# Start-up of the attention phase: separate staging for every projection weight piece, new load order, low-part splits shared between two engines

A Trainium2 kernel in raw Bass, reviewed for correctness before it was run.

## The reference

~~~python
import numpy as np
import jax
import jax.numpy as jnp
def _softmax(x, axis=-1):
    return jax.nn.softmax(x, axis=axis)
def _gelu(x):
    return jax.nn.gelu(x, approximate=True)
def _silu(x):
    return jax.nn.silu(x)
def _sigmoid(x):
    return jax.nn.sigmoid(x)
def _layernorm(x, axis=-1, eps=1e-05):
    m = jnp.mean(x, axis=axis, keepdims=True)
    v = jnp.var(x, axis=axis, keepdims=True)
    return (x - m) / jnp.sqrt(v + eps)
def _scatter_add(tgt, idx, src, axis=0):
    return tgt.at[idx].add(src)
def _segment_sum(src, seg, n):
    return jax.ops.segment_sum(src, seg, n)
kernel_name = 'mk_flamingo_gated_d1_seqx_r4_3154fa'
def setup_inputs(seed: int=0):
    np.random.seed(seed)
    _w = jnp.asarray
    def _rec_inputs():
        import jax
        import jax.numpy as jnp
        _rk = jax.random.key(seed)
        x = -0.0005146 + 1 * jax.random.normal(jax.random.fold_in(_rk, 1), (16, 256, 256), jnp.float32)
        _lenS = 256 - jax.random.randint(jax.random.fold_in(_rk, 7), (16,), 0, max(1, 256 // 4) + 1, jnp.int32)
        _lenS2 = 77 - jax.random.randint(jax.random.fold_in(_rk, 8), (16,), 0, max(1, 77 // 4) + 1, jnp.int32)
        _ctx_1024P = jax.random.normal(jax.random.fold_in(_rk, 11), (16, 16, 256), jnp.float32)
        _ctx_1024c = jax.random.dirichlet(jax.random.fold_in(_rk, 511), 0.3 * jnp.ones((16,), jnp.float32), (16, 77))
        _ctx_1024t = jnp.einsum('bsk,bkd->bsd', _ctx_1024c, _ctx_1024P)
        _ctx_1024t = _ctx_1024t * jax.lax.rsqrt(jnp.mean(jnp.square(_ctx_1024t)) + 1e-12) * 0.953939
        ctx_1024 = -0.000392918 + 0.999932 * (_ctx_1024t + 0.3 * jax.random.normal(jax.random.fold_in(_rk, 611), (16, 77, 256), jnp.float32))
        _g = jax.random.normal(jax.random.fold_in(_rk, 9001), (2, 1), jnp.float32)
        _g = jnp.sign(_g) * jnp.maximum(jnp.abs(_g), 1.0) + (_g == 0) * 1.0
        g_xattn = _g[0]
        g_ffn = _g[1]
        return (x, ctx_1024, g_xattn, g_ffn)
    x, ctx_1024, g_xattn, g_ffn = _rec_inputs()
    def _L0_xattn_setup():
        import jax, jax.numpy as jnp
        import numpy as np
        DIM = 256
        DIM_HEAD = 64
        HEADS = 16
        INNER = DIM_HEAD * HEADS
        EPS = 1e-05
        def layer_norm(x, g, b):
            m = jnp.mean(x, axis=-1, keepdims=True)
            v = jnp.mean(jnp.square(x - m), axis=-1, keepdims=True)
            return (x - m) * jax.lax.rsqrt(v + EPS) * g + b
        key = jax.random.key(seed)
        ks = jax.random.split(key, 8)
        B, N_IMG, N_LAT = (4, 1024, 128)
        std = 1.0 / np.sqrt(DIM)
        return {'image_embeds': jax.random.normal(ks[0], (B, N_IMG, DIM), dtype=jnp.float32), 'latents': jax.random.normal(ks[1], (B, N_LAT, DIM), dtype=jnp.float32), 'ln1_g': jnp.ones((DIM,), jnp.float32), 'ln1_b': jnp.zeros((DIM,), jnp.float32), 'ln2_g': jnp.ones((DIM,), jnp.float32), 'ln2_b': jnp.zeros((DIM,), jnp.float32), 'Wq': jax.random.normal(ks[2], (DIM, INNER), dtype=jnp.float32) * std, 'Wkv': jax.random.normal(ks[3], (DIM, 2 * INNER), dtype=jnp.float32) * std, 'Wo': jax.random.normal(ks[4], (INNER, DIM), dtype=jnp.float32) * std}
    _L0_xattn_all = _L0_xattn_setup()
    _L0_xattn_in = {k: v for k, v in _L0_xattn_all.items() if k in ('ln1_g', 'ln1_b', 'ln2_g', 'ln2_b', 'Wq', 'Wkv', 'Wo')}
    del _L0_xattn_all
    def _L0_ffn_setup():
        import jax, jax.numpy as jnp
        import numpy as np
        B, S, H, I, E, TOPK, KS = (4, 1024, 256, 128, 16, 2, 3)
        key = jax.random.key(seed)
        ks = jax.random.split(key, 9)
        sc = 0.02
        return {'hidden_states': jax.random.normal(ks[0], (B, S, H), dtype=jnp.float32), 'router_w': jax.random.normal(ks[1], (H, E), dtype=jnp.float32) * sc, 'router_bias': jnp.zeros((E,), dtype=jnp.float32), 'expert_gate_w': jax.random.normal(ks[2], (E - 1, H, I), dtype=jnp.float32) * sc, 'expert_up_w': jax.random.normal(ks[3], (E - 1, H, I), dtype=jnp.float32) * sc, 'expert_down_w': jax.random.normal(ks[4], (E - 1, I, H), dtype=jnp.float32) * sc, 'conv_w': jax.random.normal(ks[5], (I, H, KS), dtype=jnp.float32) * sc, 'shared_up_w': jax.random.normal(ks[6], (H, I), dtype=jnp.float32) * sc, 'shared_down_w': jax.random.normal(ks[7], (I, H), dtype=jnp.float32) * sc}
    _L0_ffn_all = _L0_ffn_setup()
    _L0_ffn_in = {k: v for k, v in _L0_ffn_all.items() if k in ('router_w', 'router_bias', 'expert_gate_w', 'expert_up_w', 'expert_down_w', 'conv_w', 'shared_up_w', 'shared_down_w')}
    del _L0_ffn_all
    return {'x': x, 'ctx_1024': ctx_1024, 'g_xattn': g_xattn, 'g_ffn': g_ffn, 'L0_xattn_ln1_g': _L0_xattn_in['ln1_g'], 'L0_xattn_ln1_b': _L0_xattn_in['ln1_b'], 'L0_xattn_ln2_g': _L0_xattn_in['ln2_g'], 'L0_xattn_ln2_b': _L0_xattn_in['ln2_b'], 'L0_xattn_Wq': _L0_xattn_in['Wq'], 'L0_xattn_Wkv': _L0_xattn_in['Wkv'], 'L0_xattn_Wo': _L0_xattn_in['Wo'], 'L0_ffn_router_w': _L0_ffn_in['router_w'], 'L0_ffn_router_bias': _L0_ffn_in['router_bias'], 'L0_ffn_expert_gate_w': _L0_ffn_in['expert_gate_w'], 'L0_ffn_expert_up_w': _L0_ffn_in['expert_up_w'], 'L0_ffn_expert_down_w': _L0_ffn_in['expert_down_w'], 'L0_ffn_conv_w': _L0_ffn_in['conv_w'], 'L0_ffn_shared_up_w': _L0_ffn_in['shared_up_w'], 'L0_ffn_shared_down_w': _L0_ffn_in['shared_down_w']}
def reference(x, ctx_1024, g_xattn, g_ffn, L0_xattn_ln1_g, L0_xattn_ln1_b, L0_xattn_ln2_g, L0_xattn_ln2_b, L0_xattn_Wq, L0_xattn_Wkv, L0_xattn_Wo, L0_ffn_router_w, L0_ffn_router_bias, L0_ffn_expert_gate_w, L0_ffn_expert_up_w, L0_ffn_expert_down_w, L0_ffn_conv_w, L0_ffn_shared_up_w, L0_ffn_shared_down_w):
    import jax
    import jax.numpy as jnp
    def _L0_xattn_ref(image_embeds, latents, ln1_g, ln1_b, ln2_g, ln2_b, Wq, Wkv, Wo):
        import jax, jax.numpy as jnp
        import numpy as np
        DIM = 256
        DIM_HEAD = 64
        HEADS = 16
        INNER = DIM_HEAD * HEADS
        EPS = 1e-05
        def layer_norm(x, g, b):
            m = jnp.mean(x, axis=-1, keepdims=True)
            v = jnp.mean(jnp.square(x - m), axis=-1, keepdims=True)
            return (x - m) * jax.lax.rsqrt(v + EPS) * g + b
        B, S_lat, _ = latents.shape
        x = layer_norm(image_embeds, ln1_g, ln1_b)
        l = layer_norm(latents, ln2_g, ln2_b)
        q = l @ Wq
        kv_in = jnp.concatenate([x, l], axis=1)
        kv = kv_in @ Wkv
        k, v = jnp.split(kv, 2, axis=-1)
        def to_heads(t):
            return t.reshape(t.shape[0], t.shape[1], HEADS, DIM_HEAD).transpose(0, 2, 1, 3)
        q, k, v = (to_heads(q), to_heads(k), to_heads(v))
        scale = 1.0 / np.sqrt(np.sqrt(DIM_HEAD))
        w = jnp.einsum('bhqd,bhkd->bhqk', q * scale, k * scale)
        w = jax.nn.softmax(w.astype(jnp.float32), axis=-1).astype(q.dtype)
        out = jnp.einsum('bhqk,bhkd->bhqd', w, v)
        out = out.transpose(0, 2, 1, 3).reshape(B, S_lat, INNER)
        return out @ Wo
    def _L0_ffn_ref(hidden_states, router_w, router_bias, expert_gate_w, expert_up_w, expert_down_w, conv_w, shared_up_w, shared_down_w):
        import jax, jax.numpy as jnp
        import numpy as np
        B, S, H, I, E, TOPK, KS = (4, 1024, 256, 128, 16, 2, 3)
        b, s, h = hidden_states.shape
        flat = hidden_states.reshape(b * s, h)
        logits = (flat @ router_w).astype(jnp.float32) + router_bias
        probs = jax.nn.softmax(logits, axis=-1)
        top_w, top_i = jax.lax.top_k(probs, TOPK)
        norm_w = top_w / (jnp.sum(top_w, axis=-1, keepdims=True) + 1e-06)
        norm_w = norm_w.astype(hidden_states.dtype)
        combine = jnp.sum(jax.nn.one_hot(top_i, E, dtype=norm_w.dtype) * norm_w[..., None], axis=1)
        routed = combine[:, E - 1:E] * flat
        for e in range(E - 1):
            y = jax.nn.silu(flat @ expert_gate_w[e]) * (flat @ expert_up_w[e]) @ expert_down_w[e]
            routed = routed + combine[:, e:e + 1] * y
        routed = routed.reshape(b, s, h)
        x_ncw = jnp.transpose(hidden_states, (0, 2, 1))
        gate = jax.lax.conv_general_dilated(x_ncw, conv_w, window_strides=(1,), padding=[(KS - 1, 0)], dimension_numbers=('NCW', 'OIW', 'NCW'))
        gate = jnp.transpose(gate, (0, 2, 1))
        shared = jax.nn.silu(gate) * (hidden_states @ shared_up_w) @ shared_down_w
        return shared + routed
    x = x + jnp.tanh(g_xattn[0]) * _L0_xattn_ref(ctx_1024, _layernorm(x, axis=-1), L0_xattn_ln1_g, L0_xattn_ln1_b, L0_xattn_ln2_g, L0_xattn_ln2_b, L0_xattn_Wq, L0_xattn_Wkv, L0_xattn_Wo)
    x = x + jnp.tanh(g_ffn[0]) * _L0_ffn_ref(_layernorm(x, axis=-1), L0_ffn_router_w, L0_ffn_router_bias, L0_ffn_expert_gate_w, L0_ffn_expert_up_w, L0_ffn_expert_down_w, L0_ffn_conv_w, L0_ffn_shared_up_w, L0_ffn_shared_down_w)
    return x
_drawn_inputs = setup_inputs
def setup_inputs(seed=0):
    import zlib
    import numpy as np
    out = dict(_drawn_inputs(seed))
    spreads = {'L0_xattn_ln1_g': (1.0, 0.2),
     'L0_xattn_ln1_b': (0.0, 0.1),
     'L0_xattn_ln2_g': (1.0, 0.2),
     'L0_xattn_ln2_b': (0.0, 0.1),
     'L0_ffn_router_bias': (0.0, 0.1)}
    factors = {'L0_ffn_expert_gate_w': 7.412,
     'L0_ffn_expert_up_w': 7.301,
     'L0_ffn_expert_down_w': 7.325,
     'L0_ffn_conv_w': 2.875,
     'L0_ffn_shared_up_w': 2.791,
     'L0_ffn_shared_down_w': 2.795}
    for name, (base, spread) in spreads.items():
        noise = np.random.default_rng([zlib.crc32(name.encode()), seed]).standard_normal(out[name].shape)
        drawn = base * np.exp(spread * noise) if base else spread * noise
        out[name] = jnp.asarray(drawn.astype(out[name].dtype))
    for name, factor in factors.items():
        out[name] = (out[name] * factor).astype(out[name].dtype)
    return out
~~~

## The kernel before

This version passed the check below.

Parts that the change does not touch are left out, as marked.

~~~python
from contextlib import ExitStack
from collections import namedtuple
import concourse.bass as bass
from concourse import mybir
F32 = mybir.dt.float32
F32R = mybir.dt.float32r
ACT = mybir.ActivationFunctionType
ALU = mybir.AluOpType
AX = mybir.AxisListType
P = 128
HALF = P // 2
NOWHERE = 1e9
def group(**parts):
    return namedtuple("Group", list(parts))(**parts)
def build(nc, x, ctx_in, g_xattn, g_ffn, ln1_g, ln1_b, ln2_g, ln2_b, Wq, Wkv, Wo,
          router_w, router_bias, gate_w, up_w, down_w, conv_w, sh_up, sh_down, out):
    B, SQ, D = x.shape
    SC = ctx_in.shape[1]
    INNER = Wq.shape[1]
    DH = HALF
    H = INNER // DH
    PAIRS = H // 2
    KD = D // P
    QT = SQ // P
    NT = B * QT
    SKV = SQ + SC
    SKVE = SKV + SKV % 2
    KT = [(i * P, min(P, SKV - i * P)) for i in range((SKV + P - 1) // P)]
    NKT = len(KT)
    EPS = 1e-5
    SCALE = 1.0 / float(DH) ** 0.5
    assert NKT == 3 and KD == 2 and QT == 2
    with ExitStack() as keep:
        X = keep.enter_context(nc.sbuf_tensor("X", [P, NT, D], F32))
        ident = keep.enter_context(nc.sbuf_tensor("ident", [P, P], F32))
        tanh_g = keep.enter_context(nc.sbuf_tensor("tanh_g", [P, 2], F32))
        E = router_w.shape[1]
        TILES = (2 * B * SQ + E * (P - 1)) // P
        TILES += TILES % 2
        slots_x = nc.dram_tensor("slots_x", (TILES * P, D + 2), F32, kind="Internal").ap()
        routed_y = nc.dram_tensor("routed_y", (2 * B * SQ + TILES * P, D), F32, kind="Internal").ap()
# ... lines 42 to 63 left out
def routing_state(nc, keep, s):
    B, D, SQ, KD, QT, NT, E = (s[n] for n in "B D SQ KD QT NT E".split())
    U32 = mybir.dt.uint32
    def sb(name, shape, dt=F32):
        return keep.enter_context(nc.sbuf_tensor(name, shape, dt))
    def sem(name):
        return keep.enter_context(nc.semaphore(name))
    I, KS_ = s["sh_up"].shape[1], s["conv_w"].shape[2]
    assert I == P and NT * E == 512
    return group(
        I=I, KS_=KS_,
# ... lines 75 to 88 left out
def experts(nc, c, X, ident, tanh_g, kept, att, gate_w, up_w, down_w, slots_x, routed_y, out, s):
    B, SQ, D, KD, QT, NT, EPS, E, TILES = (
        s[n] for n in "B SQ D KD QT NT EPS E TILES".split())
    NE = gate_w.shape[0]
    I, KS_ = kept.I, kept.KS_
    PAD = KS_ - 1
    U32 = mybir.dt.uint32
    I32 = mybir.dt.int32
    def sb(name, shape, dt=F32):
        return c.enter_context(nc.sbuf_tensor(name, shape, dt))
    def sem(name):
        return c.enter_context(nc.semaphore(name))
# ... lines 101 to 155 left out
    EARLY = 9
    LAST = TILES + 3
    WEIGHED = QT * (B - 2)
# ... lines 159 to 189 left out
    ORDER = plan()
# ... lines 191 to 198 left out
    def sync(sp, attend):
        sp.wait_ge(att.pj_full, att.fills)
        for k in range(KD):
            rows = slice(k * P, (k + 1) * P)
            sp.dma_start(w_gu[:, :, k, 0, :], gate_w[:, rows, :].rearrange("e p i -> p e i")).then_inc(exp_in, 16)
            sp.dma_start(w_gu[:, :, k, 1, :], up_w[:, rows, :].rearrange("e p i -> p e i")).then_inc(exp_in, 16)
        sp.dma_start(w_dn[:], down_w.rearrange("e i d -> i e d")).then_inc(exp_in, 16)
        def load(i):
# ... lines 207 to 254 left out
    def scalar(act, attend):
        parts = [0]
        def shared(i):
            on = live(i, 3, B)
            if on[0]:
# ... lines 260 to 264 left out
                nc.scalar.activation(hT[:, i % 2, :, PAD:PAD + SQ],
                                     pts[:].rearrange("p (k t) -> p k t", k=KD), ACT.Copy).then_inc(hT_ready, 1)
            if on[1]:
                m = i - 1
# ... lines 269 to 277 left out
        def tile(i):
# ... lines 279 to 285 left out
            if on[2]:
                m = i - 2
                act.wait_ge(heT_full, m + 1)
                if m >= 2:
                    act.wait_ge(ey_full, m - 1)
                nc.scalar.activation(heT[:, m % 2, :], ph, ACT.Copy).then_inc(heT_ready, 1)
            if on[3]:
                m = i - 3
                act.wait_ge(ey_full, m + 1)
                if m >= 4:
                    act.wait_ge(ys_out[m % 4], 16 * (m // 4))
                nc.scalar.activation(ys[:, m % 4, :], py, ACT.Copy).then_inc(ey_ready, 1)
        follow(attend, {"shared": shared, "weights": weights, "tile": tile})
    def vector(dve, attend):
        tt, ts = nc.vector.tensor_tensor, nc.vector.tensor_scalar
        steps, parts = [0], [0]
        def then(ins):
            steps[0] += 1
            ins.then_inc(weigh, 1)
            dve.wait_ge(weigh, steps[0])
        def rows(b):
            if b >= 2:
                dve.wait_ge(t_full, b - 1)
# ... lines 309 to 342 left out
        def weights(tl):
# ... lines 344 to 348 left out
            tt(e2[:, tl], kept.best[:, tl, 1], kept.best[:, tl, 0], ALU.subtract)
            tt(ex[:, tl, :], kept.logits[:, tl, :], over_e(kept.best[:, tl, 0]), ALU.subtract).then_inc(ex_ready, 1)
            then(ts(w_id[:, tl, :], kept.choice[:, tl, :], float(E - 1), None, ALU.is_equal))
            dve.wait_ge(route_exp, 2 * parts[0])
# ... lines 353 to 394 left out
    def tensor(pe, attend):
        for i, free in enumerate(att.pj_free):
            last = max(n for n in range(att.fills) if n % len(att.pj) == i)
            pe.wait_ge(free, last // len(att.pj) + 2)
        def shared(i):
            on = live(i, 3, B)
# ... lines 401 to 483 left out
def attention(nc, c, X, ident, tanh_g, kept, x, ctx_in, g_xattn, g_ffn, ln1_g, ln1_b, ln2_g, ln2_b,
              Wq, Wkv, Wo, router_w, router_bias, conv_w, sh_up, sh_down, slots_x, s):
    B, SQ, D, SC, INNER, DH, H, PAIRS, KD, QT, SKV, SKVE, KT, NKT, EPS, SCALE, NT, E, TILES = (
        s[n] for n in "B SQ D SC INNER DH H PAIRS KD QT SKV SKVE KT NKT EPS SCALE NT E TILES".split())
    N = B * PAIRS
    UNROLL = 2 * PAIRS
    LAG_S, LAG_T, LAG_AV, LAG_Y = 1, 2, 3, 3
    V_STEPS = {0: 0, 1: 1, 2: 2, 4: 3, 5: 4, 6: 5}
    CLEARED = 8
# ... lines 493 to 495 left out
    NE = E - 1
    L_STEPS = {4: 0, 5: 1}
    def sb(name, shape, dt=F32):
        return c.enter_context(nc.sbuf_tensor(name, shape, dt))
    def sem(name):
        return c.enter_context(nc.semaphore(name))
    def banks(name, n):
        return [c.enter_context(nc.psum_tensor(f"{name}{i}", [P, 512], F32)) for i in range(n)]
    stage = sb("stage", [P, 2, INNER])
    gb = sb("gb", [P, 4, KD])
    neg_half = sb("neg_half", [P, 4])
    eps = sb("eps", [P, 4])
    carrier = sb("carrier", [P, 1])
    zeros = sb("zeros", [P, D + 2])
    ctx_t = sb("ctx_t", [P, D])
    z = sb("z", [P, QT + 1, D])
    stats = sb("stats", [P, QT + 1, 6])
    mv = sb("mv", [P, 2, QT + 1, 2])
    rstd = sb("rstd", [P, 2, QT + 1])
    lT32 = sb("lT32", [P, KD, SKVE])
    lT = sb("lT", [P, 2, 2, KD, SKVE], F32R)
    K_hl = sb("K_hl", [P, 2, 2, SKVE], F32R)
    Q_hl = sb("Q_hl", [P, 2, 2, SQ], F32R)
    V = sb("V", [P, NKT, INNER])
    neg_max = sb("neg_max", [P, 2, 4])
    sums = sb("sums", [P, 2, 4])
    inv_sum = sb("inv_sum", [P, 2, 4])
    probs = sb("probs", [P, 2, 4, SKVE])
    PT = sb("PT", [P, 2, NKT, 2 * SQ])
    OT_hl = sb("OT_hl", [P, 2, 2, SQ], F32R)
    conv_raw = stage[:, 0, 0:D * kept.KS_].rearrange("p (d k) -> p d k", k=kept.KS_)
    h_stats = sb("h_stats", [P, QT, 6])
    h_now = sb("h_now", [P, QT, 2])
    h_scale = sb("h_scale", [P, QT])
    h_consts = sb("h_consts", [P, 2, QT])
    h_send = sb("h_send", [P, 2, QT, D + 2])
    h_turned = sb("h_turned", [P, KD, SQ])
    logit = sb("logit", [P, QT, E])
    top = sb("top", [P, QT, 8])
    index = sb("index", [P, QT, 8], U32)
    hot = sb("hot", [P, 2, QT, 2, E])
    picks = sb("picks", [P, 2, QT, E])
    seen = sb("seen", [P, 2, 3, E])
    pages = sb("pages", [P, 2, E])
    room = sb("room", [P, E])
    base = sb("base", [P, E])
# ... lines 542 to 548 left out
    pool_route = sb("pool_route", [P, 1])
    with ExitStack() as weights:
        wq = weights.enter_context(nc.sbuf_tensor("wq", [P, 2, KD, INNER], F32R))
        wkv = weights.enter_context(nc.sbuf_tensor("wkv", [P, 2, KD, 2 * INNER], F32R))
        wo = weights.enter_context(nc.sbuf_tensor("wo", [P, 2, PAIRS, D], F32R))
    pj = banks("pj", 2)
    st = [c.enter_context(nc.psum_tensor(f"st{i}", [P, 2, 512], F32)) for i in range(2)]
    ov = banks("ov", 1)[0]
    yb = banks("yb", 1)[0]
    x_in = sem("x_in")
    x_rest = sem("x_rest")
    ctx_loaded = sem("ctx_loaded")
    ctx_used = sem("ctx_used")
    ln_in = sem("ln_in")
    gate_in = sem("gate_in")
    w_in = [sem("w_in0"), sem("w_in1")]
    wo_in = [sem("wo_in0"), sem("wo_in1")]
    wo_hi = sem("wo_hi")
    wo_split = sem("wo_split")
    w_hi = sem("w_hi")
    w_lo = sem("w_lo")
    consts = sem("consts")
    tables = sem("tables")
    gates = sem("gates")
    zeros_set = sem("zeros_set")
    slots_clear = sem("slots_clear")
    ln_dve = sem("ln_dve")
    ln_rstd = sem("ln_rstd")
    ln_chain = sem("ln_chain")
    rows_ready = sem("rows_ready")
    lt_ready = sem("lt_ready")
    pj_full = sem("pj_full")
    pj_free = [sem(f"pj_free{i}") for i in range(len(pj))]
    q_hi = sem("q_hi")
    k_hi = sem("k_hi")
    st_full = sem("st_full")
    maxed = sem("maxed")
# ... lines 586 to 609 left out
    STATS, VAR, ROWS, TURN, LOGITS, PICK, RANK, PAGES, SLOTS, SECOND = 13, 14, 16, 17, 19, 22, 22, 23, 26, 27
    route_in = {f: sem(f"route_in{f}") for f in (STATS, LOGITS, PICK, PAGES, SLOTS, SECOND)}
    CHAIN = {STATS: 1, LOGITS: 1, PICK: 6, PAGES: 7, SLOTS: 7, SECOND: 1}
    def fills(n):
# ... lines 614 to 617 left out
        if p in V_STEPS and b < B:
            order.append(("V", len(V_STEPS) * b + V_STEPS[p]))
        if p in L_STEPS and b + 1 < B:
            order.append(("L", KD * (b + 1) + L_STEPS[p]))
# ... lines 622 to 625 left out
    for n in range(N):
        for kind, i in fills(n):
            number[kind, i] = total
            total += 1
            in_loop += UNROLL <= n < 2 * UNROLL
    assert in_loop % (2 * len(pj)) == 0
    def filled(kind, per, bb, off):
        size, a_batch = len(pj), in_loop // 2
# ... lines 634 to 671 left out
    H_COLS = ov[:, SQ:2 * SQ]
    LOGIT_COLS = ov[:, SQ:SQ + QT * E]
    RANK_COLS = ov[:, SQ:SQ + QT * E]
    COUNT_COLS = ov[:, SQ + QT * E:SQ + QT * E + E]
    RANKS, COUNTS = ranks[:, 0:QT, :], ranks[:, QT, :]
# ... lines 677 to 799 left out
    def route_pool(pool, bb, u, has):
        at = phase(bb, u, has, VAR)
        if at:
# ... lines 803 to 807 left out
            pool.tensor_tensor(h_scale[:], h_scale[:], h_consts[:, 1], ALU.pow
                               ).then_inc(h_std, 1)
        for i, f in enumerate((SLOTS, SECOND)):
            at = phase(bb, u, has, f)
            if not at:
# ... lines 813 to 821 left out
    def route_scalar(act, bb, u, has):
        for k in range(KD):
            at = phase(bb, u, has, TURN + k)
            if at:
                j, v = at
                act.wait_ge(h_full, KD * j + k + 1)
                nc.scalar.activation(h_turned[:, k, :], H_COLS, ACT.Copy).then_inc(h_read, 1)
    def route_tensor(pe, bb, u, has):
        for k in range(KD):
# ... lines 831 to 847 left out
                                            kept.w_rt[:, k, :], start=(k == 0), stop=(k == KD - 1))
            last.then_inc(logits_full, 1)
        at = phase(bb, u, has, RANK)
        if at:
            j, v = at
            pe.wait_ge(picks_ready, j + 1)
            nc.tensor.matmul(RANK_COLS, kept.all_ones[:], seen[:, v, 0:2, :].rearrange("p a e -> p (a e)"),
                             start=True, stop=False)
            nc.tensor.matmul(RANK_COLS, kept.tri[:], picks[:, v].rearrange("p t e -> p (t e)"),
                             start=False, stop=True)
            nc.tensor.matmul(COUNT_COLS, kept.all_ones[:], seen[:, v, 2, :], start=True, stop=True
                             ).then_inc(rank_full, 1)
    def sync(sp):
        sp.dma_start(ctx_t[0:SC, :], ctx_in[0]).then_inc(ctx_loaded, 16)
        rows = x.rearrange("b (q p) d -> p (b q) d", p=P)
        first = slice(0, 2 * QT)
        sp.dma_start(X[:, first, :], rows[:, first, :]).then_inc(x_in, 16)
        for i, v in enumerate((ln1_g, ln1_b, ln2_g, ln2_b)):
            sp.dma_start(gb[:, i, :], v.rearrange("(k p) -> p k", p=P),
                         allow_slow_non_contiguous=True).then_inc(ln_in, 16)
        pieces = [(Wq, k, 0) for k in range(KD)] + [(Wkv, k, n) for n in range(2) for k in range(KD)]
        for i, (w, k, n) in enumerate(pieces):
            if i == 2:
                sp.wait_ge(ctx_used, 1)
                sp.dma_start(ctx_t[0:SC, :], ctx_in[1]).then_inc(ctx_loaded, 16)
            if i >= 2:
                sp.wait_ge(w_lo, i - 1)
            sp.dma_start(stage[:, i % 2, :], w[k * P:(k + 1) * P, n * INNER:(n + 1) * INNER]
                         ).then_inc(w_in[i % 2], 16)
        for i in range(2):
            sp.wait_ge(w_lo, len(pieces) - 1 + i)
            sp.dma_start(wo_stage(i), Wo.rearrange("(q p) d -> p q d", p=P)[:, wo_half(i), :]
                         ).then_inc(wo_in[i], 16)
        sp.wait_ge(zeros_set, 3)
        def step(bb, u, has):
            b = bb + u // PAIRS
            if isinstance(bb, int) and bb == 0 and 1 <= u <= 3:
                part = slice(u * B // 4 * QT if u > 1 else 2 * QT, (u + 1) * B // 4 * QT)
                sp.dma_start(X[:, part, :], rows[:, part, :]).then_inc(x_rest, 16)
            if isinstance(bb, int) and bb == 0 and u < TILES // CLEARED:
                sp.dma_start(slots_x[u * CLEARED * P:(u + 1) * CLEARED * P, :].rearrange("(c p) d -> p c d", p=P),
                             zeros[:].unsqueeze(1).to_broadcast([P, CLEARED, D + 2])).then_inc(slots_clear, 16)
            if isinstance(bb, int) and bb == 0 and u == 4:
                sp.wait_ge(wo_split, 2)
                sp.dma_start(conv_raw, conv_w).then_inc(kept.conv_in, 16)
                sp.dma_start(kept.w_su[:], sh_up.rearrange("(k p) i -> p k i", p=P)).then_inc(kept.misc_in, 16)
# ... lines 894 to 896 left out
            if u % PAIRS == 6 and exists(b + 2):
                sp.wait_ge(ctx_used, b + 2)
                sp.dma_start(ctx_t[0:SC, :], ctx_in[bass.ds(b + 2, 1)].rearrange("a s d -> (a s) d")
                             ).then_inc(ctx_loaded, 16)
        return pipeline(sp, step)
    def gpsimd(pool):
# ... lines 903 to 921 left out
        def step(bb, u, has):
            b, p = bb + u // PAIRS, u % PAIRS
            if isinstance(bb, int) and bb == 0 and u == 0:
                route_tables()
            if isinstance(bb, int) and bb == 0 and u == UNROLL - 1:
                pool.wait_ge(slots_clear, 16 * TILES // CLEARED)
            if isinstance(bb, int) and bb == 0 and u == 2:
                for i in range(2):
                    pool.wait_ge(wo_hi, i + 1)
                    pool.tensor_tensor(wo[:, 1, wo_half(i), :], wo_stage(i), wo[:, 0, wo_half(i), :].bitcast(F32),
                                       ALU.subtract).then_inc(wo_split, 1)
            if has(LAG_S):
                m, v = PAIRS * bb + u - LAG_S, (u - LAG_S) % 2
                pool.wait_ge(inv_ready, m + 1)
                pool.tensor_tensor(probs[:, v, 0, 0:SKV], probs[:, v, 0, 0:SKV],
                                   inv_sum[:, v, 0:1].to_broadcast([P, SKV]), ALU.mult).then_inc(normed, 1)
                for i in range(1, 4):
                    pool.tensor_scalar(probs[:, v, i, 0:SKV], probs[:, v, i, 0:SKV],
                                       inv_sum[:, v, i:i + 1], None, ALU.mult).then_inc(normed, 1)
            if p < 2 and exists(b + 1) and exists(b):
# ... lines 942 to 949 left out
            pool.memset(pages[:].rearrange("p a e -> p (a e)"), 0.0).then_inc(kept.route_consts, 1)
            pool.memset(room[:], 0.0).then_inc(kept.route_consts, 1)
            pool.memset(base[:], 0.0).then_inc(kept.route_consts, 1)
            pool.memset(pool_route[:], 0.0).then_inc(pool_steps, 1)
            pool.iota(kept.e_iota[:], [[1, E]], base=0, channel_multiplier=0,
                      allow_small_or_imprecise_dtypes=True).then_inc(kept.route_consts, 1)
            pool.iota(kept.row_id[:], [[P, NT]], base=0, channel_multiplier=1,
                      allow_small_or_imprecise_dtypes=True).then_inc(kept.route_consts, 1)
            pool.iota(kept.own_row[:], [[P, TILES]], base=2 * NT * P, channel_multiplier=1,
                      allow_small_or_imprecise_dtypes=True).then_inc(kept.route_consts, 1)
            pool.wait_ge(kept.route_consts, 11)
            pool.affine_select(out=kept.tri[:], in_=kept.tri[:], compare_op=ALU.is_gt, fill=0.0, base=0,
                               pattern=[[1, P]], channel_multiplier=-1).then_inc(kept.route_consts, 1)
        inv_std(0, 0, QT + 1)
        inv_std(0, 1, QT)
        return pipeline(pool, step)
    def scalar(act):
        act.dma_start(tanh_g[:, 0:1], g_xattn.partition_broadcast(P)).then_inc(gate_in, 16)
        act.dma_start(tanh_g[:, 1:2], g_ffn.partition_broadcast(P)).then_inc(gate_in, 16)
        hi = [wq[:, 0, k, :] for k in range(KD)] + \
             [wkv[:, 0, k, n * INNER:(n + 1) * INNER] for n in range(2) for k in range(KD)]
        for i, w in enumerate(hi):
            act.wait_ge(w_in[i % 2], 16 * (i // 2 + 1))
            nc.scalar.activation(w, stage[:, i % 2, :], ACT.Copy).then_inc(w_hi, 1)
        act.wait_ge(gate_in, 32)
        nc.scalar.activation(tanh_g[:], tanh_g[:], ACT.Tanh).then_inc(gates, 1)
        def step(bb, u, has):
            p, r = u % PAIRS, u % 2
            copy = nc.scalar.activation
            if has(LAG_S):
                m, v = PAIRS * bb + u - LAG_S, (u - LAG_S) % 2
                for i in range(4):
                    act.wait_ge(maxed, 2 * m + i // 2 + 1)
                    nc.scalar.activation(probs[:, v, i, 0:SKV], st_bank(i)[:, 0:SKV], ACT.Exp,
                                         bias=neg_max[:, v, i:i + 1],
                                         accum_out=sums[:, v, i:i + 1]).then_inc(exped, 1)
            if has(LAG_AV):
                m, v = PAIRS * bb + u - LAG_AV, (u - LAG_AV) % 2
                act.wait_ge(ov_full, m + 1)
                if known(m - 1):
                    act.wait_ge(y_full, m - 1)
                copy(OT_hl[:, v, 0, :], ov[:, 0:SQ], ACT.Copy).then_inc(ot_hi, 1)
            if has(0):
                n, bank, _, _ = filled("Q", PAIRS, bb, u)
                act.wait_ge(pj_full, n + 1)
                copy(Q_hl[:, r, 0, :], bank[:, 0:SQ], ACT.Copy, scale=SCALE).then_inc(q_hi, 1)
            if isinstance(bb, int) and bb == 0 and u == 2:
                for i in range(2):
                    act.wait_ge(wo_in[i], 16)
                    copy(wo[:, 0, wo_half(i), :], wo_stage(i), ACT.Copy).then_inc(wo_hi, 1)
            if has(0):
                n, bank, _, _ = filled("K", PAIRS, bb, u)
                act.wait_ge(pj_full, n + 1)
                copy(K_hl[:, r, 0, :], bank[:, 0:SKVE], ACT.Copy).then_inc(k_hi, 1)
            if p in V_STEPS and has(0):
                kt, half = V_STEPS[p] % NKT, V_STEPS[p] // NKT
                kn = KT[kt][1]
                n, bank, free, _ = filled("V", len(V_STEPS), bb, len(V_STEPS) * (u // PAIRS) + V_STEPS[p])
                act.wait_ge(pj_full, n + 1)
                copy(V[0:kn, kt, half * 512:(half + 1) * 512], bank[0:kn, :], ACT.Copy).then_inc(free, 1)
            if has(LAG_T):
                m, v = PAIRS * bb + u - LAG_T, (u - LAG_T) % 2
                kn = KT[2][1]
                act.wait_ge(pt_full, NKT * m + 3)
                copy(PT[0:kn, v, 2, :], st_bank(2)[0:kn, :], ACT.Copy).then_inc(pt_hi, 1)
            if isinstance(bb, int) and bb == 0 and 6 <= u < 6 + kept.KS_:
                act.wait_ge(cv_full, u - 5)
                copy(kept.w_cv[:, u - 6], H_COLS.rearrange("p (k i) -> p k i", k=KD), ACT.Copy
                     ).then_inc(kept.cv_ready, 1)
            route_scalar(act, bb, u, has)
        return pipeline(act, step)
    def vector(dve):
        tt = nc.vector.tensor_tensor
        for bank in pj_free:
            dve.sem_inc(bank, 1)
        dve.wait_ge(tables, 1)
        def layer_norm(j, part):
            src = [X[:, bass.ds(QT * j + t, 1), :].rearrange("p a d -> p (a d)") for t in range(QT)]
            C = 2 + KD
            if part == 0:
                dve.wait_ge(ctx_loaded, 16 * (j + 1))
                if isinstance(j, int) and j == 2:
                    dve.wait_ge(x_rest, 16 * 3)
                for t in range(QT):
                    nc.vector.bn_stats(stats[:, t, :], src[t])
                nc.vector.bn_stats(stats[0:SC, QT, :], ctx_t[0:SC, :]).then_inc(ln_chain, 1)
                dve.wait_ge(ln_chain, C * j + 1)
                nc.vector.memset(carrier[:], 0.0)
                for t in range(QT):
                    nc.vector.bn_aggr(mv[:, 0, t, :], stats[:, t, :])
                nc.vector.bn_aggr(mv[0:SC, 0, QT, :], stats[0:SC, QT, :]).then_inc(ln_dve, 1)
            if part == 1:
                dve.wait_ge(ln_rstd, 4 * j + 2)
                for t in range(QT):
                    nc.vector.tensor_scalar(z[:, t, :], src[t], mv[:, 0, t, 0:1], rstd[:, 0, t:t + 1],
                                            ALU.subtract, ALU.mult)
                nc.vector.tensor_scalar(z[0:SC, QT, :], ctx_t[0:SC, :], mv[0:SC, 0, QT, 0:1],
                                        rstd[0:SC, 0, QT:QT + 1], ALU.subtract, ALU.mult).then_inc(ctx_used, 1)
                dve.wait_ge(ctx_used, j + 1)
                for t in range(QT):
                    last = nc.vector.bn_stats(stats[:, t, :], z[:, t, :])
# ... lines 1051 to 1055 left out
                last.then_inc(ln_dve, 1)
            if part == 2:
                dve.wait_ge(ln_rstd, 4 * j + 4)
                for t in range(QT):
                    last = nc.vector.tensor_scalar(z[:, t, :], z[:, t, :], mv[:, 1, t, 0:1],
                                                   rstd[:, 1, t:t + 1], ALU.subtract, ALU.mult)
                last.then_inc(rows_ready, 1)
        def transposed(bb, j_off, k):
            n, bank, free, _ = filled("L", KD, bb, KD * j_off + k)
            dve.wait_ge(pj_full, n + 1)
            nc.vector.tensor_scalar(lT32[:, k, 0:SQ], bank[:, 0:SQ], gb[:, 2, k:k + 1],
                                    gb[:, 3, k:k + 1], ALU.mult, ALU.add)
            nc.vector.tensor_scalar(lT32[:, k, SQ:SKV], bank[:, SQ:SKV], gb[:, 0, k:k + 1],
                                    gb[:, 1, k:k + 1], ALU.mult, ALU.add).then_inc(free, 1)
        def split_rows(bb, j_off, k, v):
            _, _, free, value = filled("L", KD, bb, KD * j_off + k)
            dve.wait_ge(free, value + 1)
            nc.vector.tensor_copy(lT[:, v, 0, k, :], lT32[:, k, :]).then_inc(ln_chain, 1)
            dve.wait_ge(ln_chain, (2 + KD) * (bb + j_off) + 3 + k)
            tt(lT[:, v, 1, k, :], lT32[:, k, :], lT[:, v, 0, k, :].bitcast(F32), ALU.subtract).then_inc(lt_ready, 1)
        dve.wait_ge(x_in, 16)
        dve.wait_ge(ln_in, 16 * 4)
        for part in range(3):
            layer_norm(0, part)
        lo = [(wq, k, 0) for k in range(KD)] + [(wkv, k, n) for n in range(2) for k in range(KD)]
        def split_weights(pieces):
            for i in pieces:
                w, k, n = lo[i]
                dve.wait_ge(w_hi, i + 1)
                cols = slice(n * INNER, (n + 1) * INNER)
                tt(w[:, 1, k, cols], stage[:, i % 2, :], w[:, 0, k, cols].bitcast(F32), ALU.subtract).then_inc(w_lo, 1)
        split_weights(range(2))
        for k in range(KD):
            transposed(0, 0, k)
            split_rows(0, 0, k, 0)
        split_weights(range(2, 3 * KD))
        dve.wait_ge(gates, 1)
        def step(bb, u, has):
            b, p, r = bb + u // PAIRS, u % PAIRS, u % 2
            done = PAIRS - 1 + LAG_Y
            if (u - done - 1) % PAIRS == 0 and has(LAG_Y + 1):
                j = bb + (u - done - 1) // PAIRS
                dve.wait_ge(y_full, PAIRS * (j + 1))
                for t in range(QT):
                    row = X[:, bass.ds(QT * j + t, 1), :].rearrange("p a d -> p (a d)")
                    last = nc.vector.scalar_tensor_tensor(row, yb[:, t * D:(t + 1) * D], tanh_g[:, 0:1], row,
                                                          ALU.mult, ALU.add)
                last.then_inc(y_read, 1)
            if has(LAG_S):
                m, v = PAIRS * bb + u - LAG_S, (u - LAG_S) % 2
                for i in range(2):
# ... lines 1107 to 1109 left out
            if exists(b + 1) and exists(b) and p < 3:
                layer_norm(b + 1, p)
            if isinstance(bb, int) and bb == 0 and u == 12:
                dve.wait_ge(kept.route_consts, 12)
                dve.wait_ge(kept.misc_in, 16 * 4)
# ... lines 1115 to 1119 left out
            if has(LAG_AV):
                m, v = PAIRS * bb + u - LAG_AV, (u - LAG_AV) % 2
                dve.wait_ge(ot_hi, m + 1)
                tt(OT_hl[:, v, 1, :], ov[:, 0:SQ], OT_hl[:, v, 0, :].bitcast(F32), ALU.subtract
                   ).then_inc(ot_lo, 1)
            if has(0):
                _, bank, free, _ = filled("Q", PAIRS, bb, u)
                dve.wait_ge(q_hi, PAIRS * bb + u + 1)
                nc.vector.scalar_tensor_tensor(Q_hl[:, r, 1, :], bank[:, 0:SQ], SCALE,
                                               Q_hl[:, r, 0, :].bitcast(F32), ALU.mult, ALU.subtract
                                               ).then_inc(free, 1)
                _, bank, free, _ = filled("K", PAIRS, bb, u)
                dve.wait_ge(k_hi, PAIRS * bb + u + 1)
                tt(K_hl[:, r, 1, :], bank[:, 0:SKVE], K_hl[:, r, 0, :].bitcast(F32), ALU.subtract
                   ).then_inc(free, 1)
            next_rows = p in L_STEPS and exists(b + 1) and exists(b)
            if has(LAG_T):
                m, v = PAIRS * bb + u - LAG_T, (u - LAG_T) % 2
                for kt in range(2):
                    dve.wait_ge(pt_full, NKT * m + kt + 1)
                    nc.vector.tensor_copy(PT[:, v, kt, :], st_bank(kt)).then_inc(pt_lo, 1)
            if next_rows:
                transposed(bb, u // PAIRS + 1, L_STEPS[p])
# ... lines 1143 to 1145 left out
    def tensor(pe):
        mm = nc.tensor.matmul
        def split3(out, lhs, rhs):
            for k in range(KD):
                for i, (a, r) in enumerate(((0, 0), (0, 1), (1, 0))):
                    last = mm(out, lhs(a, k), rhs(r, k), start=(k == 0 and i == 0),
                              stop=(k == KD - 1 and i == 2))
            return last
        def transposes(bb, j_off, k):
# ... lines 1155 to 1159 left out
            nc.tensor.transpose(bank[:, SQ:SKV], z[0:SC, QT, k * P:(k + 1) * P],
                                ident[0:SC, 0:SC]).then_inc(pj_full, 1)
        def step(bb, u, has):
            b, p, w = bb + u // PAIRS, u % PAIRS, (u // PAIRS) % 2
            first = isinstance(bb, int) and bb == 0 and u == 0
            def turned(kt):
                m, v = PAIRS * bb + u - LAG_T, (u - LAG_T) % 2
# ... lines 1167 to 1172 left out
                for i in range(4):
                    head, qt = i % 2, i // 2
                    at = head * SQ + qt * P
                    last = nc.tensor.transpose(st_bank(kt)[0:kn, at:at + P], probs[:, v, i, k0:k0 + kn], ident[:])
                last.then_inc(pt_full, 1)
            if has(LAG_S):
# ... lines 1179 to 1186 left out
                for qt in range(QT):
                    for n, (a, a_) in enumerate(((0, 0), (0, 1), (1, 0))):
                        for head in range(2):
                            own = slice(head * HALF, (head + 1) * HALF)
                            last = mm(st_bank(2 * qt + head)[:, 0:SKVE], Q_hl[own, r, a, qt * P:(qt + 1) * P],
                                      K_hl[own, r, a_, :], start=(n == 0), stop=(n == 2))
                    last.then_inc(st_full, 1)
            if has(LAG_AV):
# ... lines 1195 to 1197 left out
                route_columns_free(pe, bb, u, has)
                part = q // (PAIRS // 2)
                if q % (PAIRS // 2) == 0:
                    last_v = len(V_STEPS) * ((u - LAG_AV) // PAIRS) + NKT * part + NKT - 1
                    _, _, vfree, vvalue = filled("V", len(V_STEPS), bb, last_v)
                    pe.wait_ge(vfree, vvalue + 1)
                pe.wait_ge(pt_lo, 2 * m + 2)
                pe.wait_ge(pt_hi, m + 1)
                for kt in range(NKT):
                    kn = KT[kt][1]
                    for half in range(2):
                        head = 2 * q + half
                        last = mm(ov[half * HALF:(half + 1) * HALF, 0:SQ], V[0:kn, kt, head * DH:(head + 1) * DH],
                                  PT[0:kn, v, kt, half * SQ:(half + 1) * SQ], start=(kt == 0), stop=(kt == NKT - 1))
                last.then_inc(ov_full, 1)
            if has(0):
                if p == 0:
                    pe.wait_ge(lt_ready, KD * (b + 1))
                if first:
                    pe.wait_ge(w_lo, KD)
                _, bank, free, value = filled("Q", PAIRS, bb, u)
                pe.wait_ge(free, value)
                split3(bank[:, 0:SQ], lambda a, k: wq[:, a, k, p * P:(p + 1) * P],
                       lambda a, k: lT[:, w, a, k, 0:SQ]).then_inc(pj_full, 1)
                if first:
                    pe.wait_ge(w_lo, 2 * KD)
                _, bank, free, value = filled("K", PAIRS, bb, u)
                pe.wait_ge(free, value)
                split3(bank[:, 0:SKVE], lambda a, k: wkv[:, a, k, p * P:(p + 1) * P],
                       lambda a, k: lT[:, w, a, k, :]).then_inc(pj_full, 1)
            if has(LAG_T):
                pe.wait_ge(normed, 4 * (PAIRS * bb + u - LAG_T + 1))
                turned(0)
                turned(1)
            if p in V_STEPS and has(0):
                kt, half = V_STEPS[p] % NKT, V_STEPS[p] // NKT
                k0, kn = KT[kt]
                if first:
                    pe.wait_ge(w_lo, 3 * KD)
                _, bank, free, value = filled("V", len(V_STEPS), bb, len(V_STEPS) * (u // PAIRS) + V_STEPS[p])
                pe.wait_ge(free, value)
                split3(bank[0:kn, :], lambda a, k: lT[:, w, a, k, k0:k0 + kn],
                       lambda a, k: wkv[:, a, k, INNER + half * 512:INNER + (half + 1) * 512]).then_inc(pj_full, 1)
            if has(LAG_T):
                turned(2)
            if p in L_STEPS and exists(b + 1) and exists(b):
                transposes(bb, u // PAIRS + 1, L_STEPS[p])
            turns_conv = isinstance(bb, int) and bb == 0 and 6 <= u < 6 + kept.KS_
            if has(LAG_Y):
                pe.wait_ge(ot_lo, PAIRS * bb + u - LAG_Y + 1)
            if turns_conv:
                if u == 6:
                    pe.wait_ge(kept.conv_in, 16)
                else:
# ... lines 1252 to 1254 left out
                last.then_inc(cv_full, 1)
            if isinstance(bb, int) and bb == 0 and u == 15:
                pe.wait_ge(kept.cv_ready, kept.KS_)
                pe.wait_ge(kept.misc_in, 16 * 4)
                pe.wait_ge(kept.route_consts, 12)
            route_tensor(pe, bb, u, has)
            if has(LAG_Y):
                m, v, q = PAIRS * bb + u - LAG_Y, (u - LAG_Y) % 2, (u - LAG_Y) % PAIRS
                if q == 0 and known(bb + (u - LAG_Y) // PAIRS):
                    pe.wait_ge(y_read, bb + (u - LAG_Y) // PAIRS)
                if isinstance(m, int) and m == 0:
                    pe.wait_ge(wo_split, 2)
                for t in range(QT):
                    for i, (a, r_) in enumerate(((0, 0), (0, 1), (1, 0))):
                        last = mm(yb[:, t * D:(t + 1) * D], OT_hl[:, v, a, t * P:(t + 1) * P], wo[:, r_, q, :],
                                  start=(q == 0 and t == 0 and i == 0), stop=(q == PAIRS - 1 and i == 2),
# ... lines 1271 to 1277 left out
    return group(
        sync=sync, gpsimd=gpsimd, scalar=scalar, vector=vector, tensor=tensor,
        V=V, pj=pj, st=st, ov=ov, yb=yb, N=N, fills=total,
# ... lines 1281 to 1283 left out
_INS = ["x", "ctx_1024", "g_xattn", "g_ffn", "L0_xattn_ln1_g", "L0_xattn_ln1_b", "L0_xattn_ln2_g",
# ... lines 1285 to 1287 left out
def kernel(**inputs):
# ... lines 1289 to 1293 left out
    args = [nc.dram_tensor(n, a.shape, mybir.dt.from_np(a.dtype), kind="ExternalInput").ap()
            for n, a in arrays.items()]
    out = nc.dram_tensor("out", inputs["x"].shape, F32, kind="ExternalOutput").ap()
# ... lines 1297 to 1299 left out
~~~

## The change

The change shortens the time before the first attention step. Each of the six Wq/Wkv pieces gets its own landing area, using the still idle `PT` and `probs` beside `stage`, so all the loads can be in flight at once and none waits for a split to free a slot. Wq is issued from the scalar queue, the key half of the low-part split moves to GpSimd under `key_lo`, and the first load of `X` shrinks to one batch, with the second batch arriving after the weights. The vector engine interleaves its splits with the first layer norm and waits for the norm parameters only when it needs them.

~~~diff
--- before.py
+++ after.py
@@ -522,8 +522,12 @@
     inv_sum = sb("inv_sum", [P, 2, 4])
     probs = sb("probs", [P, 2, 4, SKVE])
     PT = sb("PT", [P, 2, NKT, 2 * SQ])
     OT_hl = sb("OT_hl", [P, 2, 2, SQ], F32R)
+    turned_room = PT[:].rearrange("p a k q -> p (a k q)")
+    probs_room = probs[:].rearrange("p a i k -> p (a i k)")
+    w_stage = [stage[:, 0, :], stage[:, 1, :], turned_room[:, 0:INNER], turned_room[:, INNER:2 * INNER],
+               probs_room[:, 0:INNER], probs_room[:, INNER:2 * INNER]]
     conv_raw = stage[:, 0, 0:D * kept.KS_].rearrange("p (d k) -> p d k", k=kept.KS_)
     h_stats = sb("h_stats", [P, QT, 6])
     h_now = sb("h_now", [P, QT, 2])
     h_scale = sb("h_scale", [P, QT])
@@ -560,14 +564,15 @@
     ctx_loaded = sem("ctx_loaded")
     ctx_used = sem("ctx_used")
     ln_in = sem("ln_in")
     gate_in = sem("gate_in")
-    w_in = [sem("w_in0"), sem("w_in1")]
+    w_in = [sem(f"w_in{i}") for i in range(3 * KD)]
     wo_in = [sem("wo_in0"), sem("wo_in1")]
     wo_hi = sem("wo_hi")
     wo_split = sem("wo_split")
     w_hi = sem("w_hi")
     w_lo = sem("w_lo")
+    key_lo = sem("key_lo")
     consts = sem("consts")
     tables = sem("tables")
     gates = sem("gates")
     zeros_set = sem("zeros_set")
@@ -859,24 +864,20 @@
                              ).then_inc(rank_full, 1)
     def sync(sp):
         sp.dma_start(ctx_t[0:SC, :], ctx_in[0]).then_inc(ctx_loaded, 16)
         rows = x.rearrange("b (q p) d -> p (b q) d", p=P)
-        first = slice(0, 2 * QT)
-        sp.dma_start(X[:, first, :], rows[:, first, :]).then_inc(x_in, 16)
+        sp.dma_start(X[:, 0:QT, :], rows[:, 0:QT, :]).then_inc(x_in, 16)
         for i, v in enumerate((ln1_g, ln1_b, ln2_g, ln2_b)):
             sp.dma_start(gb[:, i, :], v.rearrange("(k p) -> p k", p=P),
                          allow_slow_non_contiguous=True).then_inc(ln_in, 16)
-        pieces = [(Wq, k, 0) for k in range(KD)] + [(Wkv, k, n) for n in range(2) for k in range(KD)]
-        for i, (w, k, n) in enumerate(pieces):
-            if i == 2:
-                sp.wait_ge(ctx_used, 1)
-                sp.dma_start(ctx_t[0:SC, :], ctx_in[1]).then_inc(ctx_loaded, 16)
-            if i >= 2:
-                sp.wait_ge(w_lo, i - 1)
-            sp.dma_start(stage[:, i % 2, :], w[k * P:(k + 1) * P, n * INNER:(n + 1) * INNER]
-                         ).then_inc(w_in[i % 2], 16)
+        for i in range(KD, 3 * KD):
+            k, n = i % KD, i // KD - 1
+            sp.dma_start(w_stage[i], Wkv[k * P:(k + 1) * P, n * INNER:(n + 1) * INNER]).then_inc(w_in[i], 16)
+        sp.dma_start(X[:, QT:2 * QT, :], rows[:, QT:2 * QT, :]).then_inc(x_in, 16)
+        sp.wait_ge(ctx_used, 1)
+        sp.dma_start(ctx_t[0:SC, :], ctx_in[1]).then_inc(ctx_loaded, 16)
         for i in range(2):
-            sp.wait_ge(w_lo, len(pieces) - 1 + i)
+            sp.wait_ge(w_lo, i + 1)
             sp.dma_start(wo_stage(i), Wo.rearrange("(q p) d -> p q d", p=P)[:, wo_half(i), :]
                          ).then_inc(wo_in[i], 16)
         sp.wait_ge(zeros_set, 3)
         def step(bb, u, has):
@@ -961,17 +962,23 @@
             pool.affine_select(out=kept.tri[:], in_=kept.tri[:], compare_op=ALU.is_gt, fill=0.0, base=0,
                                pattern=[[1, P]], channel_multiplier=-1).then_inc(kept.route_consts, 1)
         inv_std(0, 0, QT + 1)
         inv_std(0, 1, QT)
+        for k in range(KD):
+            pool.wait_ge(w_hi, KD + k + 1)
+            pool.tensor_tensor(wkv[:, 1, k, 0:INNER], w_stage[KD + k], wkv[:, 0, k, 0:INNER].bitcast(F32),
+                               ALU.subtract).then_inc(key_lo, 1)
         return pipeline(pool, step)
     def scalar(act):
+        for k in range(KD):
+            act.dma_start(w_stage[k], Wq[k * P:(k + 1) * P, :]).then_inc(w_in[k], 16)
         act.dma_start(tanh_g[:, 0:1], g_xattn.partition_broadcast(P)).then_inc(gate_in, 16)
         act.dma_start(tanh_g[:, 1:2], g_ffn.partition_broadcast(P)).then_inc(gate_in, 16)
         hi = [wq[:, 0, k, :] for k in range(KD)] + \
              [wkv[:, 0, k, n * INNER:(n + 1) * INNER] for n in range(2) for k in range(KD)]
         for i, w in enumerate(hi):
-            act.wait_ge(w_in[i % 2], 16 * (i // 2 + 1))
-            nc.scalar.activation(w, stage[:, i % 2, :], ACT.Copy).then_inc(w_hi, 1)
+            act.wait_ge(w_in[i], 16)
+            nc.scalar.activation(w, w_stage[i], ACT.Copy).then_inc(w_hi, 1)
         act.wait_ge(gate_in, 32)
         nc.scalar.activation(tanh_g[:], tanh_g[:], ACT.Tanh).then_inc(gates, 1)
         def step(bb, u, has):
             p, r = u % PAIRS, u % 2
@@ -1027,8 +1034,10 @@
             src = [X[:, bass.ds(QT * j + t, 1), :].rearrange("p a d -> p (a d)") for t in range(QT)]
             C = 2 + KD
             if part == 0:
                 dve.wait_ge(ctx_loaded, 16 * (j + 1))
+                if isinstance(j, int) and j == 1:
+                    dve.wait_ge(x_in, 32)
                 if isinstance(j, int) and j == 2:
                     dve.wait_ge(x_rest, 16 * 3)
                 for t in range(QT):
                     nc.vector.bn_stats(stats[:, t, :], src[t])
@@ -1073,23 +1082,25 @@
             nc.vector.tensor_copy(lT[:, v, 0, k, :], lT32[:, k, :]).then_inc(ln_chain, 1)
             dve.wait_ge(ln_chain, (2 + KD) * (bb + j_off) + 3 + k)
             tt(lT[:, v, 1, k, :], lT32[:, k, :], lT[:, v, 0, k, :].bitcast(F32), ALU.subtract).then_inc(lt_ready, 1)
         dve.wait_ge(x_in, 16)
-        dve.wait_ge(ln_in, 16 * 4)
-        for part in range(3):
+        for part in range(2):
             layer_norm(0, part)
         lo = [(wq, k, 0) for k in range(KD)] + [(wkv, k, n) for n in range(2) for k in range(KD)]
         def split_weights(pieces):
             for i in pieces:
                 w, k, n = lo[i]
                 dve.wait_ge(w_hi, i + 1)
                 cols = slice(n * INNER, (n + 1) * INNER)
-                tt(w[:, 1, k, cols], stage[:, i % 2, :], w[:, 0, k, cols].bitcast(F32), ALU.subtract).then_inc(w_lo, 1)
-        split_weights(range(2))
+                tt(w[:, 1, k, cols], w_stage[i], w[:, 0, k, cols].bitcast(F32), ALU.subtract).then_inc(w_lo, 1)
+        split_weights(range(1))
+        layer_norm(0, 2)
+        split_weights(range(1, KD))
+        dve.wait_ge(ln_in, 16 * 4)
         for k in range(KD):
             transposed(0, 0, k)
             split_rows(0, 0, k, 0)
-        split_weights(range(2, 3 * KD))
+        split_weights(range(2 * KD, 3 * KD))
         dve.wait_ge(gates, 1)
         def step(bb, u, has):
             b, p, r = bb + u // PAIRS, u % PAIRS, u % 2
             done = PAIRS - 1 + LAG_Y
@@ -1219,9 +1230,9 @@
                 pe.wait_ge(free, value)
                 split3(bank[:, 0:SQ], lambda a, k: wq[:, a, k, p * P:(p + 1) * P],
                        lambda a, k: lT[:, w, a, k, 0:SQ]).then_inc(pj_full, 1)
                 if first:
-                    pe.wait_ge(w_lo, 2 * KD)
+                    pe.wait_ge(key_lo, KD)
                 _, bank, free, value = filled("K", PAIRS, bb, u)
                 pe.wait_ge(free, value)
                 split3(bank[:, 0:SKVE], lambda a, k: wkv[:, a, k, p * P:(p + 1) * P],
                        lambda a, k: lT[:, w, a, k, :]).then_inc(pj_full, 1)
@@ -1232,9 +1243,9 @@
             if p in V_STEPS and has(0):
                 kt, half = V_STEPS[p] % NKT, V_STEPS[p] // NKT
                 k0, kn = KT[kt]
                 if first:
-                    pe.wait_ge(w_lo, 3 * KD)
+                    pe.wait_ge(w_lo, 2 * KD)
                 _, bank, free, value = filled("V", len(V_STEPS), bb, len(V_STEPS) * (u // PAIRS) + V_STEPS[p])
                 pe.wait_ge(free, value)
                 split3(bank[0:kn, :], lambda a, k: lT[:, w, a, k, k0:k0 + kn],
                        lambda a, k: wkv[:, a, k, INNER + half * 512:INNER + (half + 1) * 512]).then_inc(pj_full, 1)
~~~

## The check

The check is the build for the chip, then a run in the instruction-level simulator with its race detector on. The run must end, and the outputs must be finite and agree with the reference within bounds. The ways it can end:

A. it passes
B. a data race: two accesses to the same memory (SBUF, PSUM or DRAM) that nothing orders, a PSUM bank conflict among them
C. a semaphore race: a wait that different increments can meet, or an increment or clear that is not ordered with a wait and can change what the wait sees
D. deadlock or hang: instructions wait on each other for ever, whether the build finds the cycle, the simulator stops, or the run times out
E. NaN or inf turns up in an output or on the way
F. wrong values: finite, but they differ from the reference by more than the check allows
G. a read of memory that was never written or still holds another tile's data, or an access out of bounds
H. the build refuses the kernel: no space, an operand or instruction that the hardware rules do not allow, or a check of the builder such as low-precision accumulation
I. the chip stops the program with an error

## The review, before the run

Sizes: B=16, QT=2, KD=2, INNER=1024, PAIRS=8, SKV=333, SKVE=334.

**`x_in` (least trusted).** Before, one DMA raised `x_in` by 16 and one wait asked for 16. Now SP issues `X[:, 0:QT, :]` with `.then_inc(x_in, 16)`. It then issues four `ln_in` loads and four Wkv loads, and then `X[:, QT:2 * QT, :]`, again `.then_inc(x_in, 16)`. No wait lies between the two; `sp.wait_ge(ctx_used, 1)` comes only after the second.

The vector engine opens with `dve.wait_ge(x_in, 16)` and then runs `bn_stats` on the first batch. Both increments can be outstanding at that wait, so 16 need not mean that the first load has landed. The Trainium skill's DMA page says that each of up to 16 engines posts its own +1. It also says that two in-flight DMAs on one semaphore can satisfy a wait before the earlier has landed, and that sharing a queue gives no completion order. For example, 10 from the first and 6 from the second make 16.

`dve.wait_ge(x_in, 32)` for j == 1 is sound because it needs both loads, but it does not repair the first wait. In the code shown, other shared DMA semaphores are either awaited at their total (`ln_in` 64, `gate_in` 32, `x_rest` 48, `misc_in` 64) or have an ordering wait between loads (`ctx_loaded`). `w_in` now has six members. `x_in` is the exception. Only FIFO treatment of one queue's DMAs by the detector would save it.

**Staging bounds.** `PT` holds 2·3·512 = 3072 floats per partition and `probs` holds 2·4·334 = 2672. Two 1024-wide pieces fit in each. All are F32, and no new SBUF is allocated.

**Piece indices.** SP's i=2..5 gives (k,n) = (0,0),(1,0),(0,1),(1,1), the order of `hi` and `lo`. Safe.

**`PT` reuse.** Pieces 2 and 3 are read by ACT (`w_hi`), then by Pool after `pool.wait_ge(w_hi, KD + k + 1)`, that is 3 and 4. PE waits `key_lo` ≥ 2 at u=0. The first real writes to `PT` are at u=2 behind `pt_full`, which PE raises later. Ordered.

**`probs` reuse.** Pieces 4 and 5 are read by ACT, then by DVE, which raises `w_lo` to 4. PE waits `w_lo` ≥ 4 before V at u=0. The scores at u=1 follow in PE order, then `st_full`, `maxed` and the `Exp` that writes `probs`. Ordered. Column 333 of `probs` may keep weight data, but the shown transposes take only the keys listed in `KT`, which end at 333.

**`stage` reuse.** DVE increments `w_lo` for pieces 0, 1, 4, 5. `sp.wait_ge(w_lo, i + 1)` therefore frees half 0 after piece 0 and half 1 after piece 1. The old waits of 5 and 6 imply that `wo_stage(i)` is half i. `conv_raw` still waits `wo_split`.

**Counts.** `w_hi` reaches 6, from ACT only. `w_lo` reaches 4, from DVE only. `key_lo` reaches 2, from Pool only. PE asks for `w_lo` 2, `key_lo` 2 and `w_lo` 4. All are reachable, each from one in-order producer. Five more semaphores should fit.

**Deadlock.** ACT's copies now depend only on loads. Pool finishes both `inv_std` calls before waiting on `w_hi`. DVE waits `w_hi` ≥ 1 before `layer_norm(0, 2)`, which ACT meets without DVE. SP's `ctx_used` comes from layer-norm part 1. No cycle.

**Moved `ln_in` wait.** `gb` is first read in `transposed`, after the new position. Safe.

**Hardware rules and numerics.** Pool touches SBUF only, and already did an F32R subtract of this form for `wo`. Low parts are the same differences of the same values, and DVE and Pool write disjoint column halves of `wkv[:, 1]`.

Chances: A 25%, B 7%, C 60%, D 2%, E 1%, F 2%, G 1%, H 1%, I 1%.

Forecast: C.

## The result

The version failed with a semaphore race.

~~~text
SemaphoreRace: SP (I-62) increments semaphore 106:x_in from 16 to 32 and is not ordered after DVE (I-4263)'s wait for it >= 16, which can be met by SP (I-53) (incremented it to 16) and also by this update: on hardware the wait may pass after either.
~~~

## The repair

A later version passed the same check. Against the failing version:

~~~diff
--- before.py
+++ after.py
@@ -565,18 +565,19 @@
     ctx_used = sem("ctx_used")
     ln_in = sem("ln_in")
     gate_in = sem("gate_in")
     w_in = [sem(f"w_in{i}") for i in range(3 * KD)]
     wo_in = [sem("wo_in0"), sem("wo_in1")]
     wo_hi = sem("wo_hi")
     wo_split = sem("wo_split")
     w_hi = sem("w_hi")
     w_lo = sem("w_lo")
+    x_second = sem("x_second")
     key_lo = sem("key_lo")
     consts = sem("consts")
     tables = sem("tables")
     gates = sem("gates")
     zeros_set = sem("zeros_set")
     slots_clear = sem("slots_clear")
     ln_dve = sem("ln_dve")
     ln_rstd = sem("ln_rstd")
     ln_chain = sem("ln_chain")
@@ -866,19 +867,19 @@
         sp.dma_start(ctx_t[0:SC, :], ctx_in[0]).then_inc(ctx_loaded, 16)
         rows = x.rearrange("b (q p) d -> p (b q) d", p=P)
         sp.dma_start(X[:, 0:QT, :], rows[:, 0:QT, :]).then_inc(x_in, 16)
         for i, v in enumerate((ln1_g, ln1_b, ln2_g, ln2_b)):
             sp.dma_start(gb[:, i, :], v.rearrange("(k p) -> p k", p=P),
                          allow_slow_non_contiguous=True).then_inc(ln_in, 16)
         for i in range(KD, 3 * KD):
             k, n = i % KD, i // KD - 1
             sp.dma_start(w_stage[i], Wkv[k * P:(k + 1) * P, n * INNER:(n + 1) * INNER]).then_inc(w_in[i], 16)
-        sp.dma_start(X[:, QT:2 * QT, :], rows[:, QT:2 * QT, :]).then_inc(x_in, 16)
+        sp.dma_start(X[:, QT:2 * QT, :], rows[:, QT:2 * QT, :]).then_inc(x_second, 16)
         sp.wait_ge(ctx_used, 1)
         sp.dma_start(ctx_t[0:SC, :], ctx_in[1]).then_inc(ctx_loaded, 16)
         for i in range(2):
             sp.wait_ge(w_lo, i + 1)
             sp.dma_start(wo_stage(i), Wo.rearrange("(q p) d -> p q d", p=P)[:, wo_half(i), :]
                          ).then_inc(wo_in[i], 16)
         sp.wait_ge(zeros_set, 3)
         def step(bb, u, has):
             b = bb + u // PAIRS
@@ -1030,19 +1031,19 @@
         for bank in pj_free:
             dve.sem_inc(bank, 1)
         dve.wait_ge(tables, 1)
         def layer_norm(j, part):
             src = [X[:, bass.ds(QT * j + t, 1), :].rearrange("p a d -> p (a d)") for t in range(QT)]
             C = 2 + KD
             if part == 0:
                 dve.wait_ge(ctx_loaded, 16 * (j + 1))
                 if isinstance(j, int) and j == 1:
-                    dve.wait_ge(x_in, 32)
+                    dve.wait_ge(x_second, 16)
                 if isinstance(j, int) and j == 2:
                     dve.wait_ge(x_rest, 16 * 3)
                 for t in range(QT):
                     nc.vector.bn_stats(stats[:, t, :], src[t])
                 nc.vector.bn_stats(stats[0:SC, QT, :], ctx_t[0:SC, :]).then_inc(ln_chain, 1)
                 dve.wait_ge(ln_chain, C * j + 1)
                 nc.vector.memset(carrier[:], 0.0)
                 for t in range(QT):
                     nc.vector.bn_aggr(mv[:, 0, t, :], stats[:, t, :])
~~~

## Which parts matter

Each of these was run through the same check:

- only the part of the repair at lines 574 to 574 (from `key_lo = sem("key_lo")`) of the failing version: failed with a semaphore race, as before
- the repair without its part at lines 875 to 875 (from `sp.dma_start(X[:, QT:2 * QT, :], rows[:, QT:2 * QT, :]).then_inc(x_in,`) of the failing version: failed with a semaphore race, as before
- the repair without its part at lines 1039 to 1039 (from `dve.wait_ge(x_in, 32)`) of the failing version: deadlocked ("DeadlockException: Deadlock detected! / simulate(): machine quiescent with 77 timeline(s) still parked — deadlock: /   core 0 I-1912: parked on SemWait { wait: SyncWait { sync_type: semaphore, id: 136, ant_name: Some("pj_full"), wait_mode: sem_ge_imm, wait_value: Some(5), wait_reg: None }, receive_overhead_ns: 8 }")

## Why

The fault is that two loads of `X` share one semaphore while both are in flight. On SP the change issues `sp.dma_start(X[:, 0:QT, :], rows[:, 0:QT, :]).then_inc(x_in, 16)`. It then issues four loads on `ln_in` and four Wkv loads on `w_in`. After those comes `sp.dma_start(X[:, QT:2 * QT, :], rows[:, QT:2 * QT, :]).then_inc(x_in, 16)`. Nothing in that stretch waits. The first wait that follows, `sp.wait_ge(ctx_used, 1)`, stands after the second load of `X`.

The instruction numbers agree with this. If SP (I-53) is the first load of `X`, four `ln_in` loads and four Wkv loads take I-54 to I-61. The second load of `X` is then I-62, the one the message names.

The vector engine opens its work on the first batch with `dve.wait_ge(x_in, 16)`. It means "batch 0 has landed". The semaphore runs 0, 16, 32, and the step from 16 to 32 is not ordered after that wait. The first 16 counts to arrive may therefore come from either load, which is what the message says: "on hardware the wait may pass after either". The new `dve.wait_ge(x_in, 32)` for `j == 1` asks for the total and is sound, but it does nothing for the earlier wait.

The version before had one DMA for both batches, so `x_in` had a single increment. The same `sync` function also shows a safe shared semaphore. `ctx_loaded` gets its second increment only after `sp.wait_ge(ctx_used, 1)`, and DVE raises `ctx_used` after it has passed its first `ctx_loaded` wait.

The repair has three parts. The runs show that the last two are needed; both use the name that the first declares:

- The declaration `x_second = sem("x_second")` alone failed with the same race.
- Moving the second load to `.then_inc(x_second, 16)` is what removes the race. Without this part the race remained.
- Changing the wait to `dve.wait_ge(x_second, 16)` keeps the machine running. Without it the run deadlocked.

That deadlock follows from the counts. The loads come first in code order, in `sync`. The waiter is `dve.wait_ge(x_in, 32)`, reached when the vector engine's first step runs layer norm 1 ahead of its Q and K splits. With the second load on `x_second`, `x_in` stops at 16, so the count that DVE waits for never comes. The splits behind it raise the `pj_free` semaphores that PE needs to refill a bank. A parked wait for `pj_full` of 5 is the expected consequence. The message lists one of 77 parked timelines and does not name its engine.

This is a cure and not a silencing. Each of `x_in` and `x_second` now carries exactly one DMA, so 16 on either can only mean that its own load is complete.

The rest of the change has nothing to do with the failure. The repair leaves the new staging areas, the `key_lo` split on GpSimd, the Wq loads on the scalar queue and the moved `ln_in` wait as they were, and the later version passed.

Two other fixes fit the code but are not run. The second load could be issued after `sp.wait_ge(ctx_used, 1)`. Alternatively DVE could wait for `x_in` of 32 at the start, which gives up the earlier start on batch 0.

## On a chip

Yes, it could do harm. The Trainium skill's page "DMA: Bandwidth & Descriptors" says that a DMA runs on up to 16 engines that finish independently, each adding its own count, and that two in-flight DMAs on one semaphore can pass a wait before the earlier one has landed, which was observed on trn2 as stale partitions. Here `bn_stats` could then read parts of batch 0 of `X` that have not arrived; how often that would happen with these loads, nothing shown tells.

## The review in hindsight

The review was right. It named `x_in` as the place of least trust. The deciding step was listing SP's instructions between the two increments and noting "No wait lies between the two; `sp.wait_ge(ctx_used, 1)` comes only after the second." It then set that against `dve.wait_ge(x_in, 16)`.

It also saw that the added wait for 32 "does not repair the first wait", which is the step most likely to mislead a reader. The contrast with `ctx_loaded`, and with semaphores awaited only at their total, narrowed the suspicion to one semaphore.

The doubt it left about `x_in` was whether the detector would treat a queue's DMAs as FIFO. The result closes that: both increments come from SP, and the tool still refused the wait. The places it called safe (the `PT`, `probs` and `stage` reuse, and the `w_lo` and `key_lo` counts) stayed unchanged in the version that passed.

## What to carry to other kernels

When one DMA is split in two, look at every wait on its semaphore. A wait for less than the total of what is in flight does not say which transfer landed, even when both come from one queue.
Check that each transfer has its own semaphore, that the second one is issued only after the consumer's first wait (or another wait for the first transfer) has passed, or that every wait asks for the total. When an increment moves to another semaphore, check every wait that counted on it: here the old wait for 32 could no longer be met.
